# A change to a kernel

A Trainium2 kernel in raw Bass. Each change is traced through the code before it is run; then its result is given, and at the end why.

## The inputs

From the reference program:

~~~python
kernel_name = 'mk_seq_preln_d1_jaxref_r8_11cc29'
~~~

The reference program's inputs, by name, type and shape:

~~~text
L0_attn_x: float32 [4, 256, 512]
L0_attn_in_proj_w: float32 [18560, 512]
L0_attn_conv_w: float32 [10240, 1, 4]
L0_attn_conv_b: float32 [10240]
L0_attn_dt_bias: float32 [128]
L0_attn_A_log: float32 [128]
L0_attn_D: float32 [128]
L0_attn_norm_w: float32 [8192]
L0_attn_out_proj_w: float32 [512, 8192]
L0_ffn_w1: float32 [1792, 512]
L0_ffn_w1_scale: float32 [14, 4]
L0_ffn_w3: float32 [1792, 512]
L0_ffn_w3_scale: float32 [14, 4]
L0_ffn_w2: float32 [512, 1792]
L0_ffn_w2_scale: float32 [4, 14]
~~~

## The kernel

This version passes the check below. Parts that the changes do not touch are left out, as marked.

~~~python
from contextlib import ExitStack
import concourse.bass as bass
from concourse import mybir
F32 = mybir.dt.float32
F32R = mybir.dt.float32r
BF16 = mybir.dt.bfloat16
ALU = mybir.AluOpType
ACT = mybir.ActivationFunctionType
AX = mybir.AxisListType.X
P = 128
B, S, HID = 4, 256, 512
H, HD, N, G, K = 128, 64, 128, 8, 4
INTER = H * HD
TOK = B * S
HALF = TOK // 2
TT = TOK // P
KD = HID // P
TILES = INTER // P
TPG = TILES // G
PAR = K + 3
FF = 1792
FC = 256
# ... lines 23 to 28 left out
class Tally:
    def __init__(self, sem, start, step, window=0):
        self.sem, self.start, self.step, self.win = sem, start, step, window
    def at(self, g, j, n):
        return g * (TPG * self.step + self.win) + j * self.step + (self.start + n)
    def window(self, g, n):
        return g * (TPG * self.step + self.win) + (TPG * self.step + self.start + n)
def over_tiles(eng, step, window):
    with eng.Fori(0, G - 1) as g:
        with eng.Fori(0, TPG // 2 - 1) as p:
            step(g, 2 * p, 0, True, True, True)
            step(g, 2 * p + 1, 1, True, True, True)
        step(g, TPG - 2, 0, True, True, True)
        step(g, TPG - 1, 1, True, True, False)
        window(g, True)
    with eng.Fori(0, TPG // 2 - 1) as p:
        step(G - 1, 2 * p, 0, True, True, True)
        step(G - 1, 2 * p + 1, 1, True, True, True)
    step(G - 1, TPG - 2, 0, True, False, True)
    step(G - 1, TPG - 1, 1, False, False, False)
    window(G - 1, False)
BLOCKS = [(t, kk) for t in range(TT) for kk in range(2)]
LAST_BLOCKS = [(0, 0), (1, 0), (2, 0), (0, 1), (1, 1), (2, 1)] + BLOCKS[6:]
# ... lines 52 to 58 left out
def mamba_ffn(nc, x, win, wdt, par, parbc, dt_bias, a_log, wout, w1, w3, w2, s1, s3, s2, out):
    rows = nc.dram_tensor("rows", (H, 2, PARTS, B, P), BF16, kind="Internal").ap()
    faded = nc.dram_tensor("faded", (H, HALF), F32, kind="Internal").ap()
    with ExitStack() as ctx:
# ... lines 63 to 66 left out
        xhi = sb("xhi", [P, KD, TOK], F32R)
        xlo = sb("xlo", [P, KD, TOK], F32R)
        gated = sb("gated", [P, TPG, TOK])
        resid = sb("resid", [P, TT, HID])
# ... lines 71 to 76 left out
        g_hi = sb("g_hi", [P, 2, 4, P], F32R)
        g_lo = sb("g_lo", [P, 2, 4, P], F32R)
        v = sb("v", [P, 2, HALF])
        hs = sb("hs", [P, 2, TOK])
        gate = sb("gate", [P, 2, TOK])
# ... lines 82 to 90 left out
        sq = sb("sq", [P, HALF])
        after, bias_bc, nega_bc = [sq[:, i * P:(i + 1) * P] for i in range(3)]
        sqacc = sb("sqacc", [P, TOK])
# ... lines 94 to 103 left out
        rg = sb("rg", [P, TT])
# ... lines 105 to 116 left out
        fh = flat[:, 3 * TOK:4 * TOK].rearrange("p (a f) -> p a f", a=4)
        s1_sb, s3_sb, s2_sb = [xdt[:, i, 0:NFC * 8].rearrange("p (c n k) -> p c n k", c=NFC, n=2) for i in range(3)]
        up_hi = [w_hi[:, :, :, :].rearrange("p a b f -> p (a b) f"), wo_hi[:, 0:4, :]]
        up_lo = [w_lo[:, :, :, :].rearrange("p a b f -> p (a b) f"), wo_lo[:, 0:4, :]]
# ... lines 121 to 130 left out
        proj = [bank("proj0"), bank("proj1")]
        decay = [ctx.enter_context(nc.psum_tensor(f"decay{z}", [P, 2 * HALF], F32)) for z in range(2)]
        diff = [decay[0][:, 0:HALF], decay[0][:, HALF:2 * HALF]]
        ypair = ctx.enter_context(nc.psum_tensor("y", [P, 2 * HALF], F32))
        ybank = [ypair[:, 0:HALF], ypair[:, HALF:2 * HALF]]
# ... lines 136 to 146 left out
        n1 = {k: sem(f"norm1_{k}") for k in ("var", "rstd", "x", "turned", "upper", "lower")}
        n2 = {k: sem(f"norm2_{k}") for k in ("var", "rstd", "x", "turned", "upper", "lower")}
# ... lines 149 to 180 left out
        taken = Tally(sem("proj_taken"), 8, 4, 4)
        tap = Tally(sem("tap_done"), 6, 2, 4)
        convs = Tally(sem("conv_inner"), 12, 4, 8)
        tanh = Tally(sem("tanh_done"), 8, 4, 4)
# ... lines 185 to 193 left out
        ysum = Tally(sem("y_summed"), 2, 2)
        gdone = Tally(sem("gated_done"), 2, 2)
        sqs = Tally(sem("squares_done"), 0, 2)
        sacc = Tally(sem("squares_added"), 2, 2)
# ... lines 198 to 204 left out
        zeroed = Tally(sem("squares_zeroed"), 1, 0, 1)
        ghi = Tally(sem("g_upper"), 1, 0, 16)
        glo = Tally(sem("g_lower"), 2, 0, 16)
# ... lines 208 to 214 left out
        f_lod = sem("ffn_w_lower")
        f_gu = sem("ffn_gu_ready")
        f_th = sem("ffn_tanh")
        f_h = sem("ffn_h_quantised")
        f_chain = sem("ffn_vector_chain")
        f_tr = sem("ffn_h_transposed")
        f_hth = sem("ffn_hT_upper")
        f_htl = sem("ffn_hT_lower")
        f_y = sem("ffn_y_ready")
        f_acc = sem("ffn_y_added")
        block = ctx.enter_context(nc.Block())
        def halves(t, h):
# ... lines 227 to 232 stand in the diff
        def _(sp):
            for t in range(0, TT, 2):
                sp.dma_start(resid[:, t, :], x[t * P:(t + 1) * P, :]).then_inc(s_x[t], 16)
            sp.dma_start(wdt_raw, wdt).then_inc(s_wdt, 16)
            sp.dma_start(bias_bc, dt_bias.partition_broadcast(P)).then_inc(s_par, 16)
            def load_pair(n, before):
# ... lines 239 to 244 left out
            def load_rows(t, par_):
                for z in range(2):
                    for head in range(2):
                        first = 32 * (2 * z + head)
                        src = rows[bass.ds(2 * t + head, 1), z, :, :, :]
                        sp.dma_start(row_r[first:first + PARTS, par_, :], src.rearrange("a k b l -> (a k) (b l)"))\
                            .then_inc(s_rowq[par_], 16)
                        sp.dma_start(row_l[first + PARTS:first + PARTS + PARTS * B, par_, :],
                                     src.rearrange("a k b l -> (a k b) l")).then_inc(s_rowq[par_], 16)
            def load_fade(t):
                for head in range(2):
                    sp.dma_start(fade_l[:, head, :], faded[bass.ds(2 * t + head, 1), :]
# ... lines 257 to 274 left out
            def step(g, j, par_, nxt, nxt2, ahead):
# ... lines 276 to 284 left out
            def window(g, nxt):
                if nxt:
                    load_pair(9 * g + 11, split.window(g, 0))
# ... lines 288 to 290 left out
            def load_ffn(c, first):
                for w, src in enumerate((w1, w3, w2)):
                    if not first:
                        sp.wait_ge(f_hid, 3 * c + w - 2)
                        sp.wait_ge(f_lod, 3 * c + w - 2)
# ... lines 296 to 303 left out
            for t in range(TT):
                sp.wait_ge(f_acc, TT * (NFC - 1) + t + 3)
                sp.dma_start(out[t * P:(t + 1) * P, :], resid[:, t, :]).then_inc(s_out, 16)
            sp.wait_ge(s_out, 16 * TT)
        @block.gpsimd
        def _(pool):
            e = nc.gpsimd
            pool.sem_inc(gdone.sem, 2)
            pool.sem_inc(sacc.sem, 2)
            pool.sem_inc(glo.sem, 2)
# ... lines 314 to 342 left out
            e.memset(sqacc[:, :], 0.0).then_inc(zeroed.sem, 1)
            pool.wait_ge(s_wdt_split, 1)
            e.tensor_tensor(wo_lo[:, 0, :], wdt_raw, wo_hi[:, 0, :].bitcast(F32), ALU.subtract)\
                .then_inc(s_wdt_split, 1)
            def split_piece(slot, i, parts):
                pool.wait_ge(upper.sem, parts + (i + 1))
                e.tensor_tensor(w_lo[:, slot, i, :], w_raw[:, i, :],
                                w_hi[:, slot, i, :].bitcast(F32), ALU.subtract).then_inc(split.sem, 1)
# ... lines 351 to 356 left out
            e.tensor_tensor(rem, acum, parts[:, 0, :], ALU.subtract).then_inc(s_rest[0], 1)
            pool.wait_ge(s_rest[0], 1)
            pool.wait_ge(s_part[1], 1)
            e.tensor_tensor(parts[:, 2, :], rem, parts[:, 1, :], ALU.subtract).then_inc(s_part[2], 1)
            split_pair(1, 4)
            def weigh_past(g, j):
                pool.wait_ge(s_fade, (32 * TPG) * g + 32 * j + 32)
                pool.wait_ge(cbd.sem, cbd.at(g, 0, 0))
                pool.wait_ge(yready.sem, yready.at(g, j, 0))
                e.tensor_tensor(M[:, 4:6, :], fade_l[:, :, :], cb[:, 1:2, :].broadcast_to([P, 2, HALF]), ALU.mult)\
                    .then_inc(pdone.sem, 1)
            weigh_past(0, 0)
            def lower(g, i, nxt):
                t, kk = (BLOCKS if nxt else LAST_BLOCKS)[i]
# ... lines 371 to 378 stand in the diff
            def step(g, j, par_, nxt, nxt2, ahead):
                if nxt2:
                    split_pair(par_, split.at(g, j, 0))
                pool.wait_ge(wohi.sem, wohi.at(g, j, 1))
                e.tensor_tensor(wo_lo[:, bass.ds(j, 1), :].rearrange("p a f -> p (a f)"), wo_raw[:, :],
                                wo_hi[:, bass.ds(j, 1), :].rearrange("p a f -> p (a f)").bitcast(F32),
# ... lines 385 to 416 stand in the diff
                    if i == (3 if nxt else 4):
                        pool.wait_ge(rdone.sem, rdone.window(g, 1))
                        e.tensor_tensor(rg[:, :], rg[:, :], minus_half[:, :], ALU.pow).then_inc(rroot.sem, 1)
                    if i in (8, 10) and nxt:
                        split_piece(1, i // 10, split.window(g, 0))
                    if not nxt:
                        if i == 5 or (i > 5 and i % 2 == 0):
                            done = i // 2 - 2
                            roots(n2, TT + done + 1, done + 1, done, 1)
                        if i == 5:
                            pool.wait_ge(s_ffs, 48)
                        if i in (5, 9):
                            dequantise(0, i // 8)
                        if i in (7, 11):
                            ffn_lower(0, 0, i // 8)
                if nxt:
                    weigh_past(g + 1, 0)
                if not nxt:
                    for t in range(TT - 2, TT):
                        roots(n2, TT + t + 1, t + 1, t, 1)
            def dequantise(c, w):
                sc = (s1_sb, s3_sb, s2_sb)[w]
                pool.wait_ge(f_ld[w], 16 * c + 16)
                if w < 2:
                    raw = f_raw[w].rearrange("p k (n f) -> p n k f", n=2)
                    scale = sc[:, bass.ds(c, 1), :, :].rearrange("p a n k -> p (a n) k")
                else:
                    raw = f_raw[w].rearrange("p k (n f) -> p k n f", n=4)
                    scale = sc[:, bass.ds(c, 1), :, :].rearrange("p a k n -> p (a k) n")
                shape = list(raw.shape)
                e.tensor_tensor(raw, raw, scale.unsqueeze(3).broadcast_to(shape), ALU.mult).then_inc(f_deq, 1)
            def ffn_lower(c, par_, w):
                pool.wait_ge(f_hid, 3 * c + w + 1)
                e.tensor_tensor(f_split(up_lo, down_lo, par_, w), f_raw[w],
                                f_split(up_hi, down_hi, par_, w).bitcast(F32), ALU.subtract).then_inc(f_lod, 1)
# ... lines 452 to 460 left out
        def _(act):
            e = nc.scalar
            act.sem_inc(ghi.sem, 1)
            for t in range(1, TT, 2):
                act.dma_start(resid[:, t, :], x[t * P:(t + 1) * P, :]).then_inc(s_x[t], 16)
# ... lines 466 to 468 left out
            def x_upper(n, t):
                act.wait_ge(n["turned"], t + 1)
                e.copy(xhi[:, :, t * P:(t + 1) * P],
                       turned_to(n, t)[:, :].rearrange("p (k f) -> p k f", k=KD)).then_inc(n["upper"], 1)
# ... lines 473 to 486 left out
            for h in range(2):
                act.wait_ge(s_dtp, h + 1)
                e.copy(halves(dt_heads, h), ybank[h][:, :]).then_inc(s_dtc, 1)
# ... lines 490 to 501 left out
            def hs_tanh(dst, h, ntaken):
                act.wait_ge(taken.sem, ntaken)
                e.activation(halves(dst, h), v[:, h, :], ACT.Tanh).then_inc(tanh.sem, 1)
            def gate_tanh(dst, h, nready, banks=proj):
                act.wait_ge(ready.sem, nready)
                e.activation(halves(dst, h), banks[h][:, :], ACT.Tanh, scale=0.5).then_inc(tanh.sem, 1)
# ... lines 508 to 510 left out
            e.activation(dtq, dte, ACT.Tanh, scale=0.5).then_inc(s_th, 1)
            act.wait_ge(s_th, 1)
            e.activation(dte, dte, ACT.Exp, scale=-1.0).then_inc(s_exp, 1)
# ... lines 514 to 519 left out
            for h in range(2):
                e.copy(halves(acum, h), ybank[h][:, :]).then_inc(s_cumread, 1)
# ... lines 522 to 555 left out
            def bounded(g, j, z):
                act.wait_ge(dready.sem, dready.at(g, j, z + 1))
                e.activation(decay[z][:, :], decay[z][:, :], ACT.Relu, scale=-1.0).then_inc(dbound.sem, 1)
            def exponential(g, j, z):
                act.wait_ge(dbound.sem, dbound.at(g, j, z + 1))
                e.activation(decay[z][:, :], decay[z][:, :], ACT.Exp, scale=-1.0).then_inc(edone.sem, 1)
# ... lines 562 to 567 left out
            def g_upper(g, i, nxt):
                t, kk = (BLOCKS if nxt else LAST_BLOCKS)[i]
                if i == 0 and not nxt:
                    act.wait_ge(gdone.sem, gdone.at(g, 4, 0))
                if i == (0 if nxt else 3):
                    act.wait_ge(gdone.sem, gdone.window(g, 0))
                act.wait_ge(gused.sem, gused.window(g, i - 1))
                act.wait_ge(glo.sem, glo.window(g, i - 1))
                e.copy(g_hi[:, i % 2, :, :], gated[:, 4 * kk:4 * kk + 4, t * P:(t + 1) * P]).then_inc(ghi.sem, 1)
            def step(g, j, par_, nxt, nxt2, ahead):
# ... lines 578 to 580 left out
                if nxt2:
# ... lines 582 to 585 left out
                e.activation(wo_raw[:, :], wo_raw[:, :], ACT.Copy,
                             scale=par_sb[:, bass.ds(TPG * g + j, 1), K + 2:K + 3].rearrange("p a b -> p (a b)"))\
# ... lines 588 to 591 left out
                e.copy(wo_hi[:, bass.ds(j, 1), :].rearrange("p a f -> p (a f)"), wo_raw[:, :])\
                    .then_inc(wohi.sem, 1)
                if not nxt2:
                    for i in range(2) if nxt else (2,):
                        g_upper(g, i, False)
                if nxt:
                    act.wait_ge(gdone.sem, gdone.at(g, j, 0))
                    hs_tanh(hs[:, 1 - par_, :], 0, taken.at(g, j, 1))
                if ahead:
                    bounded(g, j + 1, 0)
                if nxt:
                    hs_tanh(hs[:, 1 - par_, :], 1, taken.at(g, j, 2))
                if ahead:
                    bounded(g, j + 1, 1)
                if nxt:
                    gate_tanh(gate[:, 1 - par_, :], 0, ready.at(g, j, 3))
                if ahead:
                    exponential(g, j + 1, 0)
# ... lines 610 to 623 stand in the diff
                    bc_tile(g + 1, 0, ready.window(g, 0), taken.window(g, 0), silu.window(g, 0))
                if nxt:
                    g_upper(g, 0, nxt)
                    g_upper(g, 1, nxt)
                    bc_tile(g + 1, 1, ready.window(g, 0), taken.window(g, 0), silu.window(g, 0),
                            lambda: g_upper(g, 2, nxt))
                for i in range(3 if nxt else 4, 16):
                    g_upper(g, i, nxt)
                    if i == 7 and nxt:
                        upper_pair(1, 9 * g + 11)
                    if not nxt:
                        if i in (6, 10):
# ... lines 636 to 656 stand in the diff
                    act.wait_ge(f_tr, TT * c + t + 3)
                    act.wait_ge(f_y, TT * c + t + 1)
                    e.copy(ht_hi[:, t % 2, :, :], diff[t % 2][:, 0:FC].rearrange("p (a f) -> p a f", a=2))\
                        .then_inc(f_hth, 1)
                for t in range(TT):
                    if t < TT - 1:
                        tanh_half(c, t + 1)
                    elif nxt:
                        tanh_half(c + 1, 0)
# ... lines 666 to 669 left out
                    if first and t in (1, 2):
                        x_upper(n2, TT - 3 + t)
# ... lines 672 to 674 left out
        def _(pe):
            e = nc.tensor
            def three(o, hi_l, lo_l, hi_r, lo_r, first, last):
                e.matmul(o, hi_l, hi_r, start=first, stop=False)
                e.matmul(o, hi_l, lo_r, start=False, stop=False)
                return e.matmul(o, lo_l, hi_r, start=False, stop=last)
# ... lines 681 to 684 left out
            def turn_x(n, t, src):
                pe.wait_ge(n["x"], t + 1)
                ring = 2 if n is n2 else 4
                if t >= ring:
                    pe.wait_ge(n["lower"], t - ring + 1)
                for k in range(KD):
                    mm = e.transpose(turned_to(n, t)[:, k * P:(k + 1) * P], src[:, k * P:(k + 1) * P], ident[:, :])
                mm.then_inc(n["turned"], 1)
# ... lines 693 to 696 left out
            for h in range(2):
                pe.wait_ge(n1["lower"], TT // 2 * (h + 1))
                for k in range(KD):
                    mm = three(ybank[h][:, :], wo_hi[:, 0, k * P:(k + 1) * P], wo_lo[:, 0, k * P:(k + 1) * P],
                               xhi[:, k, h * HALF:(h + 1) * HALF], xlo[:, k, h * HALF:(h + 1) * HALF],
                               k == 0, k == KD - 1)
                mm.then_inc(s_dtp, 1)
            def project(slot, piece, h, nsplit, nfree, banks=proj):
                pe.wait_ge(split.sem, nsplit)
                if nfree is not None:
                    pe.wait_ge(taken.sem, nfree)
                for k in range(KD):
                    mm = three(banks[h][:, :], w_hi[:, slot, piece, k * P:(k + 1) * P],
# ... lines 710 to 712 left out
                mm.then_inc(ready.sem, 1)
# ... lines 714 to 718 left out
            for h in range(2):
                pe.wait_ge(s_dtc, h + 1)
                for c in range(TT // 2):
                    first = h * HALF + c * P
                    mm = e.transpose(dt_turned[h][:, c * P:(c + 1) * P], dt_heads[:, first:first + P], ident[:, :])
                mm.then_inc(s_dtt, 1)
# ... lines 725 to 727 left out
            for c in range(TT):
                mm = e.matmul(ybank[c // 4][:, (c % 4) * P:(c % 4 + 1) * P], dta[:, c * P:(c + 1) * P],
                              upto[:, :], start=True, stop=True)
            mm.then_inc(s_cum, 1)
            for b in range(B):
                mm = e.matmul(misc[:, b * P:(b + 1) * P], after, dta[:, 2 * b * P:(2 * b + 1) * P],
                              start=True, stop=True)
            mm.then_inc(s_cum, 1)
            def cbs(nsilu, first_own, past):
                pe.wait_ge(silu.sem, nsilu)
                for b in range(B):
                    first, second = 2 * b * P, (2 * b + 1) * P
                    cols = slice(b * P, (b + 1) * P)
                    e.matmul(first_own[:, cols], bc[:, 0, first:first + P], bc[:, 1, first:first + P], start=True, stop=True)
                    e.matmul(past[:, cols], bc[:, 0, first:first + P], bc[:, 1, second:second + P], start=True, stop=True)
                    mm = e.matmul(misc[:, cols], bc[:, 0, second:second + P], bc[:, 1, second:second + P], start=True, stop=True)
                mm.then_inc(cbr.sem, 1)
# ... lines 745 to 749 left out
            pe.wait_ge(taken.sem, 4)
            pe.wait_ge(s_fade_s, 1)
            cbs(4, *proj)
            first_unit(7)
            pe.wait_ge(taken.sem, 6)
            def exponents(g, j, par_):
# ... lines 756 to 758 left out
                for z in range(2):
                    for head in range(2):
                        first = 32 * (2 * z + head)
                        mm = e.matmul(decay[z][:, head * HALF:(head + 1) * HALF],
                                      row_l[first:first + PARTS + PARTS * B, par_, :],
                                      row_r[first:first + PARTS + PARTS * B, par_, :], start=True, stop=True)
                    mm.then_inc(dready.sem, 1)
            pe.wait_ge(s_marks, 48)
            pe.wait_ge(s_const, 12)
            exponents(0, 0, 0)
# ... lines 769 to 785 stand in the diff
                    kt = 4 * kk + k
                    e.matmul(o, g_hi[:, i % 2, k, :], wo_hi[:, kt, :], start=first, stop=False)
                    e.matmul(o, g_hi[:, i % 2, k, :], wo_lo[:, kt, :], start=False, stop=False)
                    mm = e.matmul(o, g_lo[:, i % 2, k, :], wo_hi[:, kt, :], start=False, stop=last)
                mm.then_inc(gused.sem, 1)
            def step(g, j, par_, nxt, nxt2, ahead):
                t = hs[:, par_, :]
                def turn():
                    pe.wait_ge(silu.sem, silu.at(g, j, 0))
                    pe.wait_ge(ysum.sem, ysum.at(g, j, 0))
                    pe.wait_ge(oadded.sem, oadded.at(g, 0, 0))
                    for c in range(TT):
                        mm = e.transpose(ypair[:, c * P:(c + 1) * P], t[:, c * P:(c + 1) * P], ident[:, :])
                    mm.then_inc(turned.sem, 1)
                def unit(n):
                    project(1 - par_, n // 2, n % 2, split.at(g, j, n // 2 - 1), taken.at(g, j, n - 1))
                def y():
# ... lines 803 to 805 left out
                    for b in range(B):
                        cols = slice(b * P, (b + 1) * P)
                        for z, part, slot, inputs in ((0, 0, 0, xdt[:, 2 * b, :]), (1, 0, 4, xfade[:, b, :]),
                                                      (1, 1, 2, xdt[:, 2 * b + 1, :])):
                            for head in range(2):
                                mm = e.matmul(
                                    ybank[b // 2][head * HD:(head + 1) * HD,
# ... lines 813 to 815 left out
                        if b % 2:
                            mm.then_inc(yready.sem, 1)
# ... lines 818 to 821 left out
                    unit(1)
                else:
                    out_block(g, 0, False)
                y()
                if ahead:
                    exponents(g, j + 1, 1 - par_)
# ... lines 828 to 833 stand in the diff
                        if n == 2:
                            pe.wait_ge(mdone.sem, mdone.window(g, 0))
                        project(1, n // 2, n % 2, split.window(g, n // 2 - 1), taken.window(g, min(n - 1, 0)),
                                bc_banks[1][n // 2])
                def variances():
                    pe.wait_ge(s_const, 13)
                    pe.wait_ge(sacc.sem, sacc.window(g, 0))
                    for t in range(TT):
                        mm = e.matmul(misc[:, t:t + 1], sqacc[:, t * P:(t + 1) * P], ones[:, :],
                                      start=True, stop=True)
                    mm.then_inc(varr.sem, 1)
                if nxt:
                    variances()
# ... lines 847 to 873 stand in the diff
                pe.wait_ge(f_acc, TT * c + t + 1)
                for k in range(2):
                    mm = three(ybank[t % 2][:, :], ht_hi[:, t % 2, k, :], ht_lo[:, t % 2, k, :],
                               down_hi[par_][:, k, :], down_lo[par_][:, k, :],
                               k == 0, k == 1)
                mm.then_inc(f_y, 1)
            def chunk(c, par_, nxt, first):
                for t in range(TT):
                    if t < TT - 1:
                        gate_up(c, par_, t + 1, first)
                    elif nxt:
                        gate_up(c + 1, 1 - par_, 0, False)
                    if t:
                        down(c, par_, t - 1)
                    elif not first:
                        down(c - 1, 1 - par_, TT - 1)
                    if first and t in (1, 2):
                        pe.wait_ge(f_htl, t + 2)
                        turn_x(n2, TT - 3 + t, hs[:, (TT - 3 + t) % 2, 0:HID])
                    pe.wait_ge(f_h, TT * c + t + 3)
                    pe.wait_ge(f_htl, TT * c + t + 1)
                    if first and t < 4:
                        pe.wait_ge(n2["lower"], t + 5)
                    for k in range(2):
                        mm = e.transpose(diff[t % 2][:, k * P:(k + 1) * P], fh[:, 2 + t % 2, k * P:(k + 1) * P], ident[:, :])
                    mm.then_inc(f_tr, 1)
# ... lines 900 to 903 left out
        def _(dve):
# ... lines 905 to 910 left out
            dve.sem_inc(ysum.sem, 2)
            dve.sem_inc(oadded.sem, 2)
            dve.sem_inc(f_h, 2)
# ... lines 914 to 921 left out
            def x_lower(n, t):
                dve.wait_ge(n["upper"], t + 1)
                cols = slice(t * P, (t + 1) * P)
                e.tensor_tensor(xlo[:, :, cols], turned_to(n, t)[:, :].rearrange("p (k f) -> p k f", k=KD),
                                xhi[:, :, cols].bitcast(F32), ALU.subtract).then_inc(n["lower"], 1)
# ... lines 927 to 940 left out
            e.tensor_scalar(par_sb[:, :, 0:K + 1], par_sb[:, :, 0:K + 1], 0.5, None, ALU.mult).then_inc(s_halved, 1)
            e.tensor_scalar(parbc_sb[:, :, :, :], parbc_sb[:, :, :, :], 0.5, None, ALU.mult).then_inc(s_halved, 1)
            def conv_rest(h, weights, ntap, nconv, between=None, banks=proj):
                dve.wait_ge(tap.sem, ntap)
                dst, src = per_batch(v[:, h, :]), per_batch(banks[h][:, :])
                for d in range(1, K):
                    if d > 1:
                        dve.wait_ge(convs.sem, nconv + (d - 1))
                    e.scalar_tensor_tensor(dst[:, :, d:S], src[:, :, 0:S - d], weights(K - 1 - d),
                                           dst[:, :, d:S], ALU.mult, ALU.add)\
                        .then_inc(taken.sem if d == K - 1 else convs.sem, 1)
# ... lines 952 to 957 left out
            def hs_silu(dst, h, ntanh):
                dve.wait_ge(tanh.sem, ntanh)
                e.scalar_tensor_tensor(halves(dst, h), halves(dst, h), 1.0, v[:, h, :], ALU.add, ALU.mult)\
                    .then_inc(silu.sem, 1)
            def gate_silu(dst, h, ntanh, banks=proj):
                dve.wait_ge(tanh.sem, ntanh)
                e.scalar_tensor_tensor(halves(dst, h), halves(dst, h), 1.0, banks[h][:, :], ALU.add, ALU.mult)\
                    .then_inc(taken.sem, 1)
# ... lines 966 to 972 left out
            for h in range(2):
                dve.wait_ge(s_dtt, h + 1)
                e.tensor_tensor(halves(dtv, h).rearrange("p (t f) -> p t f", t=4),
                                dt_turned[h][:, :].rearrange("p (t f) -> p t f", t=4),
                                bias_bc.unsqueeze(1).broadcast_to([P, 4, H]), ALU.add).then_inc(s_dtv, 1)
            dve.wait_ge(s_exp, 1)
            e.tensor_scalar(dtu, dte, 1.0, None, ALU.add).then_inc(s_u, 1)
# ... lines 980 to 1015 left out
            for h in range(2):
                hs_silu(hs[:, 0, :], h, h + 5)
            gate_silu(gate[:, 0, :], 0, 7, ybank)
            gate_silu(gate[:, 0, :], 1, 8, ybank)
            dve.wait_ge(s_fade_s, 1)
            e.tensor_tensor(fade_s[:, :, :], fade_s[:, :, :],
                            dt[:, :, :].rearrange("p (b z) h -> p z b h", z=2)[:, 0, :, :], ALU.mult)\
                .then_inc(s_fade_dt, 1)
            def weigh_own(g, j, z):
                dve.wait_ge(edone.sem, edone.at(g, j, z + 1))
                dve.wait_ge(yready.sem, yready.at(g, j, 0))
                e.tensor_tensor(M[:, 2 * z:2 * z + 2, :], decay[z][:, :].rearrange("p (a f) -> p a f", a=2),
                                cb[:, 2 * z:2 * z + 1, :].broadcast_to([P, 2, HALF]), ALU.mult)\
# ... lines 1029 to 1032 left out
            def step(g, j, par_, nxt, nxt2, ahead):
                t = TPG * g + j
                y = hs[:, par_, :]
                def times_dt():
# ... lines 1037 to 1039 left out
                    scale = dt[:, :, bass.ds(2 * t, 2)].unsqueeze(3).broadcast_to([P, TT, 2, HD])
                    e.tensor_tensor(xdt[:, :, :].rearrange("p c (a f) -> p c a f", a=2), src, scale, ALU.mult)\
                        .then_inc(xdts.sem, 1)
                    src = ypair[:, :].rearrange("p (b z a f) -> p z b a f", b=B, z=2, a=2)[:, 0, :, :, :]
                    scale = fade_s[:, :, bass.ds(2 * t, 2)].unsqueeze(3).broadcast_to([P, B, 2, HD])
                    e.tensor_tensor(xfade[:, :, :].rearrange("p b (a f) -> p b a f", a=2), src, scale, ALU.mult)\
# ... lines 1046 to 1051 stand in the diff
                              lambda: hs_silu(hs[:, 1 - par_, :], 0, tanh.at(g, j, 1)))
# ... lines 1053 to 1067 stand in the diff
                    for i in range(2):
                        bc_tile(g + 1, i, tap.window(g, 0), convs.window(g, 0), tanh.window(g, 0),
                                bc_banks[1][i])
# ... lines 1071 to 1083 stand in the diff
                    if not nxt:
                        dve.wait_ge(oadded.sem, oadded.window(g, t + 1))
                        moments(t)
                        if t == 0:
                            dve.wait_ge(gdone.sem, gdone.window(g, 0))
                        else:
# ... lines 1090 to 1095 stand in the diff
                if not nxt:
                    x_lower(n2, TT - 3)
            def second_norm(t):
                dve.wait_ge(n2["rstd"], t + 1)
                link(normalise(nbank[t % 2][:, :], t))
                reciprocals(t, nbank[t % 2][:, :], nbank[(t + 1) % 2][:, 0:KD], KD, link)
                if t >= 2:
                    dve.wait_ge(n2["turned"], t - 1)
                requantise(hs[:, t % 2, 0:HID], nbank[t % 2][:, :], t, KD).then_inc(n2["x"], 1)
            def reciprocals(t, src, peak, blocks, link):
                q = qs[:, t % 2, 0:blocks]
                link(e.tensor_reduce(peak, src.rearrange("p (n f) -> p n f", n=blocks), AX, ALU.max,
                                     apply_absolute_value=True))
                link(e.tensor_scalar(q, peak, 1.0 / FP8_MAX, 1e-12, ALU.mult, ALU.add))
                link(e.reciprocal(qr[:, t % 2, 0:blocks], q))
            def requantise(dst, src, t, blocks):
                for n in range(blocks):
                    cols = slice(n * QB, (n + 1) * QB)
# ... lines 1114 to 1120 stand in the diff
                made = [0]
                def chain(ins):
                    made[0] += 1
                    ins.then_inc(f_chain, 1)
                    dve.wait_ge(f_chain, CHAIN * n + made[0])
                dve.wait_ge(f_th, n + 1)
                g2, h = fh[:, t % 2, :], proj[t % 2][:, FC:2 * FC]
                chain(e.scalar_tensor_tensor(g2, g2, 1.0, proj[t % 2][:, 0:FC], ALU.add, ALU.mult))
                chain(e.scalar_tensor_tensor(h, g2, 0.5, h, ALU.mult, ALU.mult))
                reciprocals(t, h, proj[t % 2][:, 0:2], 2, chain)
# ... lines 1131 to 1137 stand in the diff
                e.tensor_tensor(resid[:, t, :], resid[:, t, :], ybank[t % 2][:, :], ALU.add).then_inc(f_acc, 1)
            def chunk(c, par_, nxt, first):
                def h_lower(t):
                    dve.wait_ge(f_hth, TT * c + t + 1)
                    e.tensor_tensor(ht_lo[:, t % 2, :, :], diff[t % 2][:, 0:FC].rearrange("p (a f) -> p a f", a=2),
                                    ht_hi[:, t % 2, :, :].bitcast(F32), ALU.subtract).then_inc(f_htl, 1)
                for t in range(TT):
                    if t < TT - 1:
                        hidden(c, t + 1)
                    elif nxt:
                        hidden(c + 1, 0)
                    if first and t in (1, 2):
                        x_lower(n2, TT - 3 + t)
                    h_lower(t)
                    if first and t == 0:
# ... lines 1153 to 1155 left out
                    elif not first:
# ... lines 1157 to 1160 left out
def kernel(**inputs):
# ... lines 1162 to 1166 left out
    x = a["attn_x"].reshape(TOK, HID)
    w = a["attn_in_proj_w"].reshape(-1, P, KD, P).transpose(0, 3, 2, 1).reshape(-1, P, HID)
    gate, hs, bm, cm = w[:TILES], w[TILES:2 * TILES], w[2 * TILES:2 * TILES + G], w[2 * TILES + G:2 * TILES + 2 * G]
# ... lines 1170 to 1183 left out
    ordered = {
        "x": x, "win": _np.stack(order), "wdt": w[-1], "par": par, "parbc": parbc,
        "dt_bias": a["attn_dt_bias"], "a_log": a["attn_A_log"],
        "wout": a["attn_out_proj_w"].T.reshape(TILES, P, HID),
        "w1": up[0], "w3": up[1], "w2": down,
        "s1": a["ffn_w1_scale"].reshape(NFC, FC // QB, KD), "s3": a["ffn_w3_scale"].reshape(NFC, FC // QB, KD),
# ... lines 1190 to 1201 left out
~~~

## The check

Each version is built for the chip and then run in the instruction-level simulator with its race detector on. The run must end, and the outputs must be finite and agree with the reference within bounds. A version can fail by a data race, a semaphore race, a deadlock, NaN or inf, wrong values, a read of memory that it has not written, or a refusal by the build. The simulator fills memory that was never written with NaN and refuses most reads of bytes that still belong to an earlier tile.

## Change 1, to the kernel above

~~~diff
--- before.py
+++ after.py
@@ -227,6 +227,8 @@
             return t[:, h * HALF:(h + 1) * HALF]
         def turned_to(n, t):
             return diff[t % 2] if n is n2 else xbank[t % 4]
+        def out_bank(t, nxt):
+            return ybank[t % 2] if nxt or t > 2 else (proj[0], proj[1], diff[1])[t]
         def per_batch(ap):
             return ap.rearrange("p (b s) -> p b s", b=2)
         @block.sync
@@ -371,8 +373,10 @@
                 pool.wait_ge(ghi.sem, ghi.window(g, i + 1))
                 if i == 0 and not nxt:
                     pool.wait_ge(gdone.sem, gdone.at(g, 4, 0))
-                if i == (0 if nxt else 3):
+                if i == (0 if nxt else 4):
                     pool.wait_ge(gdone.sem, gdone.window(g, 0))
+                if i == 4 and not nxt:
+                    pool.wait_ge(glo.sem, glo.window(g, 4))
                 pool.wait_ge(gused.sem, gused.window(g, i - 1))
                 e.tensor_tensor(g_lo[:, i % 2, :, :], gated[:, 4 * kk:4 * kk + 4, t * P:(t + 1) * P],
                                 g_hi[:, i % 2, :, :].bitcast(F32), ALU.subtract).then_inc(glo.sem, 1)
@@ -385,32 +389,35 @@
                                 ALU.subtract).then_inc(wolo.sem, 1)
                 if not nxt2:
                     lower(g, 0 if nxt else 2, False)
-                pool.wait_ge(ghi.sem, ghi.at(g, 0, 0))
-                pool.wait_ge(glo.sem, glo.at(g, 0, 0))
-                for h in range(2):
-                    pool.wait_ge(ysum.sem, ysum.at(g, j, h + 1))
-                    pool.wait_ge(taken.sem, taken.at(g, j, 0))
-                    e.tensor_tensor(gated[:, bass.ds(j, 1), h * HALF:(h + 1) * HALF],
-                                    hs[:, par_:par_ + 1, h * HALF:(h + 1) * HALF],
-                                    gate[:, par_:par_ + 1, h * HALF:(h + 1) * HALF], ALU.mult)\
-                        .then_inc(gdone.sem, 1)
+                if nxt:
+                    pool.wait_ge(ghi.sem, ghi.at(g, 0, 0))
+                    pool.wait_ge(glo.sem, glo.at(g, 0, 0))
+                    for h in range(2):
+                        pool.wait_ge(ysum.sem, ysum.at(g, j, h + 1))
+                        pool.wait_ge(taken.sem, taken.at(g, j, 0))
+                        e.tensor_tensor(gated[:, bass.ds(j, 1), h * HALF:(h + 1) * HALF],
+                                        hs[:, par_:par_ + 1, h * HALF:(h + 1) * HALF],
+                                        gate[:, par_:par_ + 1, h * HALF:(h + 1) * HALF], ALU.mult)\
+                            .then_inc(gdone.sem, 1)
                 if ahead:
                     weigh_past(g, j + 1)
                 if nxt and not nxt2:
                     lower(g, 1, False)
                 pool.wait_ge(zeroed.sem, zeroed.at(g, 0, 0))
                 for h in range(2):
-                    if nxt:
+                    square = sq[:, :]
+                    if nxt2:
                         pool.wait_ge(gdone.sem, gdone.at(g, j, h + 1))
                         pool.wait_ge(sacc.sem, sacc.at(g, j, h))
                         pool.sem_inc(s_held_p)
                         one = gated[:, bass.ds(j, 1), h * HALF:(h + 1) * HALF].rearrange("p a f -> p (a f)")
-                        e.tensor_tensor(sq[:, :], one, one, ALU.mult).then_inc(sqs.sem, 1)
+                        e.tensor_tensor(square, one, one, ALU.mult).then_inc(sqs.sem, 1)
+                    else:
+                        square = halves(gate[:, par_, :], h)
+                        pool.wait_ge(sacc.sem, sacc.at(g, j, h))
                     pool.wait_ge(sqs.sem, sqs.at(g, j, h + 1))
-                    e.tensor_tensor(halves(sqacc, h), halves(sqacc, h), sq[:, :], ALU.add)\
+                    e.tensor_tensor(halves(sqacc, h), halves(sqacc, h), square, ALU.add)\
                         .then_inc(sacc.sem, 1)
-                    if not nxt and h == 0:
-                        lower(g, 3, False)
             def window(g, nxt):
                 for i in range(0 if nxt else 4, 16):
                     lower(g, i, nxt)
@@ -610,14 +617,13 @@
                     exponential(g, j + 1, 1)
                 if nxt:
                     gate_tanh(gate[:, 1 - par_, :], 1, ready.at(g, j, 4))
-                if not nxt:
+                if not nxt2:
                     for h in range(2):
                         act.wait_ge(gdone.sem, gdone.at(g, j, h + 1))
-                        act.wait_ge(sacc.sem, sacc.at(g, j, h))
-                        e.activation(sq[:, :], gated[:, bass.ds(j, 1), h * HALF:(h + 1) * HALF]
+                        e.activation(halves(gate[:, par_, :], h), gated[:, bass.ds(j, 1), h * HALF:(h + 1) * HALF]
                                      .rearrange("p a f -> p (a f)"), ACT.Square).then_inc(sqs.sem, 1)
-                        if h == 0:
-                            g_upper(g, 3, False)
+                if not nxt:
+                    g_upper(g, 3, False)
             def window(g, nxt):
                 if nxt:
                     act.wait_ge(yready.sem, yready.window(g, 0))
@@ -636,21 +642,22 @@
                             weights_upper(0, 0, i // 8)
                         if i >= 7 and i % 2:
                             x_upper(n2, (i - 7) // 2)
+                        if i == 15:
+                            tanh_half(0, 0)
                 if nxt:
                     decays(g + 1, 0)
                 if not nxt:
                     x_upper(n2, TT - 3)
+            def tanh_half(c, t):
+                act.wait_ge(f_gu, TT * c + t + 1)
+                act.wait_ge(f_h, TT * c + t + 1)
+                e.activation(fh[:, t % 2, :], proj[t % 2][:, 0:FC], ACT.Tanh, scale=0.5).then_inc(f_th, 1)
             def weights_upper(c, par_, w):
                 act.wait_ge(f_deq, 3 * c + w + 1)
                 e.copy(f_split(up_hi, down_hi, par_, w), f_raw[w]).then_inc(f_hid, 1)
             over_tiles(act, step, window)
             act.wait_ge(gused.sem, gused.window(G - 1, 2 * TT))
             act.wait_ge(glo.sem, glo.window(G - 1, 16))
-            def tanh_half(c, t):
-                act.wait_ge(f_gu, TT * c + t + 1)
-                act.wait_ge(f_h, TT * c + t + 1)
-                e.activation(fh[:, t % 2, :], proj[t % 2][:, 0:FC], ACT.Tanh, scale=0.5).then_inc(f_th, 1)
-            tanh_half(0, 0)
             weights_upper(0, 0, 2)
             def chunk(c, par_, nxt, first):
                 def h_upper(t):
@@ -769,17 +776,17 @@
             pe.wait_ge(taken.sem, 8)
             def out_block(g, i, nxt):
                 t, kk = (BLOCKS if nxt else LAST_BLOCKS)[i]
-                o = (proj if t < 2 and not nxt else ybank)[t % 2][:, :]
+                o = out_bank(t, nxt)[:, :]
                 if i == (0 if nxt else 3):
                     pe.wait_ge(wolo.sem, wolo.window(g, 0))
                 elif i == 0:
                     pe.wait_ge(wolo.sem, wolo.at(g, 4, 0))
-                if i == (0 if nxt else 2):
-                    pe.wait_ge(ysum.sem, ysum.window(g, 0))
+                if i == (0 if nxt else 6):
+                    pe.wait_ge((ysum if nxt else gdone).sem, (ysum if nxt else gdone).window(g, 0))
                 if i < 2 and not nxt:
                     pe.wait_ge(taken.sem, taken.at(g, TPG - 1, i - 1))
                 pe.wait_ge(glo.sem, glo.window(g, i + 1))
-                if kk == 0 and t >= (2 if nxt else 4):
+                if kk == 0 and t >= (2 if nxt else 5):
                     pe.wait_ge(oadded.sem, oadded.window(g, t - 1))
                 for k in range(4):
                     first, last = kk == 0 and k == 0, kk == 1 and k == 3
@@ -828,6 +835,16 @@
                 if nxt:
                     unit(2)
                     unit(3)
+            def gate_up(c, par_, t, first):
+                pe.wait_ge(f_lod, 3 * c + 2)
+                pe.wait_ge(f_h, TT * c + t + 1)
+                if first:
+                    pe.wait_ge(n2["lower"], t + 1)
+                for k in range(KD):
+                    mm = three(proj[t % 2][:, :],
+                               xhi[:, k, t * P:(t + 1) * P], xlo[:, k, t * P:(t + 1) * P],
+                               up_hi[par_][:, k, :], up_lo[par_][:, k, :], k == 0, k == KD - 1)
+                mm.then_inc(f_gu, 1)
             def window(g, nxt):
                 if nxt:
                     for n in range(4):
@@ -847,27 +864,19 @@
                 for i in range(0 if nxt else 1, 16):
                     t, kk = (BLOCKS if nxt else LAST_BLOCKS)[i]
                     out_block(g, i, nxt)
-                    if i == 3 and not nxt:
+                    if i == 2 and not nxt:
                         variances()
+                    if i == 14 and not nxt:
+                        gate_up(0, 0, 0, True)
                     if i == 9 and nxt:
                         pe.wait_ge(rdone.sem, rdone.window(g, 1))
                         cbs(silu.window(g, 4), *diff)
-                    if not nxt and kk and t >= 2:
-                        turn_x(n2, t - 2, hs[:, t % 2, 0:HID])
+                    if not nxt and (i == 6 or i > 6 and kk):
+                        done = 0 if i == 6 else t - 2
+                        turn_x(n2, done, hs[:, done % 2, 0:HID])
                     if i == 13 and nxt:
                         exponents(g + 1, 0, 0)
             over_tiles(pe, step, window)
-            def gate_up(c, par_, t, first):
-                pe.wait_ge(f_lod, 3 * c + 2)
-                pe.wait_ge(f_h, TT * c + t + 1)
-                if first:
-                    pe.wait_ge(n2["lower"], t + 1)
-                for k in range(KD):
-                    mm = three(proj[t % 2][:, :],
-                               xhi[:, k, t * P:(t + 1) * P], xlo[:, k, t * P:(t + 1) * P],
-                               up_hi[par_][:, k, :], up_lo[par_][:, k, :], k == 0, k == KD - 1)
-                mm.then_inc(f_gu, 1)
-            gate_up(0, 0, 0, True)
             def down(c, par_, t):
                 pe.wait_ge(f_lod, 3 * c + 3)
                 pe.wait_ge(f_htl, TT * c + t + 3)
@@ -1046,6 +1055,10 @@
                         .then_inc(xdts.sem, 1)
                 w = tile_weights(t + 1)
                 times_dt()
+                if not nxt:
+                    gate_silu(gate[:, par_, :], 1, tanh.at(g, j, 0))
+                    dve.wait_ge(ghi.sem, ghi.at(g, 0, 0))
+                    dve.wait_ge(glo.sem, glo.at(g, 0, 0))
                 if nxt:
                     conv_rest(0, w, tap.at(g, j, 1), convs.at(g, j, 0))
                     conv_rest(1, w, tap.at(g, j, 2), convs.at(g, j, 2),
@@ -1053,15 +1066,29 @@
                 own = tile_weights(t)
                 for h in range(2):
                     dve.wait_ge(yready.sem, yready.at(g, j, h + 1))
-                    e.scalar_tensor_tensor(halves(y, h), halves(y, h), own(K + 1), ybank[h][:, :],
-                                           ALU.mult, ALU.add).then_inc(ysum.sem, 1)
+                    e.scalar_tensor_tensor(halves(y, h) if nxt else ybank[h][:, :], halves(y, h), own(K + 1),
+                                           ybank[h][:, :], ALU.mult, ALU.add).then_inc(ysum.sem, 1)
+                    if not nxt:
+                        dve.wait_ge(ysum.sem, ysum.at(g, j, h + 1))
+                        dve.wait_ge(taken.sem, taken.at(g, j, 0))
+                        e.tensor_tensor(gated[:, bass.ds(j, 1), h * HALF:(h + 1) * HALF],
+                                        ybank[h][:, :].unsqueeze(1),
+                                        gate[:, par_:par_ + 1, h * HALF:(h + 1) * HALF], ALU.mult)\
+                            .then_inc(gdone.sem, 1)
+                if not nxt:
+                    dve.wait_ge(ghi.sem, ghi.window(g, 4))
+                    dve.wait_ge(glo.sem, glo.window(g, 3))
+                    dve.wait_ge(gdone.sem, gdone.window(g, 0))
+                    t3, kk3 = LAST_BLOCKS[3]
+                    e.tensor_tensor(g_lo[:, 1, :, :], gated[:, 4 * kk3:4 * kk3 + 4, t3 * P:(t3 + 1) * P],
+                                    g_hi[:, 1, :, :].bitcast(F32), ALU.subtract).then_inc(glo.sem, 1)
                 if nxt:
                     hs_silu(hs[:, 1 - par_, :], 1, tanh.at(g, j, 2))
                     gate_silu(gate[:, 1 - par_, :], 0, tanh.at(g, j, 3))
                 if ahead:
                     weigh_own(g, j + 1, 0)
                     weigh_own(g, j + 1, 1)
-                if nxt:
+                if nxt2:
                     gate_silu(gate[:, 1 - par_, :], 1, tanh.at(g, j, 4))
             def window(g, nxt):
                 if nxt:
@@ -1071,13 +1098,15 @@
                 dve.wait_ge(varr.sem, varr.window(g, 1))
                 e.tensor_scalar(rg[:, :], misc[:, 0:TT], 1.0 / (TPG * P), 4.0 * EPS, ALU.mult, ALU.add)\
                     .then_inc(rdone.sem, 1)
-                e.memset(sqacc[:, :], 0.0).then_inc(zeroed.sem, 1)
+                if nxt:
+                    e.memset(sqacc[:, :], 0.0).then_inc(zeroed.sem, 1)
                 dve.wait_ge(rroot.sem, rroot.window(g, 1))
                 for t in range(TT):
                     done = (BLOCKS if nxt else LAST_BLOCKS).index((t, 1)) + 1
                     dve.wait_ge(gused.sem, gused.window(g, done))
                     dve.wait_ge(oadded.sem, oadded.window(g, t - 1))
-                    e.scalar_tensor_tensor(resid[:, t, :], (proj if t < 2 and not nxt else ybank)[t % 2][:, :], rg[:, t:t + 1], resid[:, t, :],
+                    e.scalar_tensor_tensor(resid[:, t, :], out_bank(t, nxt)[:, :], rg[:, t:t + 1],
+                                           resid[:, t, :],
                                            ALU.mult, ALU.add).then_inc(oadded.sem, 1)
                     if t == 3 and nxt:
                         cbs_kept(cbr.window(g, 1), diff)
@@ -1090,6 +1119,8 @@
                             second_norm(t - 1)
                         if t >= 3:
                             x_lower(n2, t - 3)
+                        if t == TT - 2:
+                            hidden(0, 0)
                 if nxt:
                     weigh_own(g + 1, 0, 0)
                     weigh_own(g + 1, 0, 1)
@@ -1114,7 +1145,6 @@
                     ins = e.tensor_scalar(dst[:, cols], src[:, cols], qr[:, t % 2, n:n + 1], qs[:, t % 2, n:n + 1],
                                           ALU.mult, ALU.mult)
                 return ins
-            over_tiles(dve, step, window)
             CHAIN = 5
             def hidden(c, t):
                 n = TT * c + t
@@ -1131,7 +1161,7 @@
                 dve.wait_ge(f_tr, n + 1)
                 requantise(fh[:, 2 + t % 2, :], h, t, 2).then_inc(f_h, 1)
                 assert made[0] == CHAIN
-            hidden(0, 0)
+            over_tiles(dve, step, window)
             def add_y(c, t):
                 dve.wait_ge(f_y, TT * c + t + 3)
                 dve.wait_ge(f_acc, TT * c + t + 2)
~~~

### Trace

1. Hunks in order.
 - Helper `out_bank`: last-window tiles t=0,1,2 go to proj[0], proj[1], diff[1]; the rest to `ybank[t % 2]`.
 - Pool `lower`: the gdone wait moves from i=3 to 4, with a new glo wait at 4.
 - Pool `step`: `gated` product only if nxt; squares only if nxt2, else read from `gate`; `lower(g, 3)` dropped.
 - ACT `step`: squares for j=6,7 of the last group go into `gate`; g_upper 3 follows them.
 - ACT window: `tanh_half(0, 0)` at i=15.
 - PE `out_block`: bank, ysum/gdone wait and oadded threshold. `gate_up` moves to i=14, variances to i=2, turn_x(0) to i=6.
 - DVE `step`: late gate_silu, y sum in `ybank`, own `gated` product, block 3 of g_lo.
 - DVE window: no last memset, `hidden(0, 0)` at t=6.

2. Which steps have nxt2 False? `over_tiles` gives only (G-1, 6) with nxt True and (G-1, 7) with nxt False. DVE step 6 skips gate_silu 1, and step 7 runs it on gate[:, 1] with `tanh.at(g, 7, 0)` = `tanh.at(g, 6, 4)`. Slot and count match. `taken` reaches 36g+36 there. PE block 0 wants 36g+35 (gate_silu 0, in step 6) and block 1 wants 36g+36, so proj[1] is not overwritten early. PE's y() precedes block 1, and DVE reaches gate_silu without waiting for block 1. No cycle.

3. Does DVE step 7 write legal operands? `scalar_tensor_tensor` reads hs (SBUF) and ybank (PSUM), and writes the same fp32 ybank element for element. The product reads `ybank[h].unsqueeze(1)` [128,1,512] and gate [128,1,512], out gated [128,1,512]. Each has one PSUM tensor input, within the Trainium skill's PSUM page limit of one, and the first's PSUM write is 4-byte. Between them stand `ysum.at(g, j, h + 1)` and `taken.at(g, j, 0)`, so both read-after-write pairs on this engine are waited.

4. Are gdone increments from two engines ordered? Pool makes those of tile 6, DVE those of tile 7. DVE first waits yready for tile 7. y() consumes M[:, 4:6], produced by weigh_past(g, 7), which Pool issues after both tile-6 products. The exact wait is in omitted lines 803-805, but those matmuls need that data in the passing code too. The order chain is product 6, weigh_past, pdone, y(), yready, DVE. ACT's squares of tile 7 wait 1 and 2 past the tile-7 base.

5. Squares in `gate`. At j=6, par_=0, ACT overwrites gate[:, 0] half h after `gdone.at(g, 6, h+1)`, so Pool's read is over. The next gate_tanh writes slot 1, and step 7 has none. At j=7 it overwrites slot 1 after DVE's product. Pool reads with `sqs.at(g, j, h+1)` and keeps `sacc.at(g, j, h)` for sqacc. sqs changes owner at j=6: ACT's increment follows gdone of tile 6, which Pool issues after its j=5 squares. The dropped ACT sacc wait guarded `sq`, which is no longer written there. The count of `s_held_p` drops; no printed line waits for it.

6. g_lo block 3. glo starts at 2, so with B=16g, `glo.window(g, n)` = B+18·0+2+n taken as window offset. Corrected: step is 0, so the value is 16g+2+n. Pool lowers 0 and 1 in step 6 and 2 in step 7, giving 16g+5. DVE waits `glo.window(g, 3)` = 16g+5 and raises to 16g+6; Pool's block 4 waits `glo.window(g, 4)` = 16g+6. The increments form one chain. Does DVE overwrite g_lo[:, 1] while PE block 1 reads it? It waits `ghi.window(g, 4)`, raised by g_upper 3, which waited `gused.window(g, 2)`, blocks 0 and 1 used. ACT's rewrite of g_hi[:, 1] for block 5 waits `glo.window(g, 4)`. Closed. Gated tiles 4..7 are covered by DVE's gdone.window wait.

7. Progress around it. ACT step 7: g_upper 2 needs block 0 used, which PE does before y(). Squares need DVE's products. g_upper 3 needs block 1, which PE does after y() with taken met. Block 2 needs Pool lower 2, at the start of Pool step 7. Variances need sacc, hence ACT squares, hence DVE products: none needs block 3. DVE then supplies block 3, and PE proceeds. Pool block 4, then rdone from DVE, which needs variances only.

8. Bank diff[1] (second half of decay[0]) for t=2. Block 2 follows y() of tile 7, whose M[:, 0:2] came from decay[0], so weigh_own has read it. The next writer is turn_x(1) at i=7, which waits `n["x"]` ≥ 2. second_norm(1) runs in DVE iteration t=2, after the resid add that reads diff[1] and the `oadded.window(g, t + 1)` wait. Does variances' misc share it? `cbs(..., *diff)` fills diff and misc together, so they differ. nbank likewise coexists with turned_to diff data in the passing loop.

9. ybank reuse. First writer is i=6, (3,0) into ybank[1], after `gdone.window` = all tile-7 products, the last readers of both halves. (4,0) takes ybank[0]. (5,0) waits `oadded.window(g, 4)`, so t=3 is added; (6,0) waits 5, (7,0) waits 6. The threshold 5 fits because t=3 and 4 have no predecessor there.

10. turn_x order: i=6→0, 7→1, 9→2, 11→3, 13→4, 15→5. turn_x(0) needs second_norm(0) at t=1: block index of (1,1) is 4, done, and roots(0) comes at Pool i=5, which needs gused 4. turn_x(4) needs x ≥ 5 at DVE t=5 (12 blocks) and lower ≥ 3, x_lower(2) in that same iteration. Both are reachable before i=14.

11. FFN start. PE gate_up after block 14 waits f_lod ≥ 2 (Pool i=7, 11) and n2 lower ≥ 1 (DVE t=3, past the proj[0] read of t=0). ACT at i=15 does x_upper(4), then tanh, needing f_gu only. DVE t=6 needs 15 or fewer blocks for resid? (6,1) is i=13, so 14; then second_norm(5), x_lower(3) with x_upper(3) at ACT i=13, and hidden(0,0) on f_th. PE's turn_x(5) needs x=6, already made. x_upper(5) follows. No loop. qs slot 0 is reused by second_norm(6) after a requantise on the same queue with link waits between. fh is carved from `flat` in omitted lines; tanh comes after y() and after f_gu, and slot-0 weights in w_hi do not touch wo_hi.

12. Definitions: gate_up, tanh_half and hidden now stand before their `over_tiles` calls. The last memset raised zeroed beyond G; Pool needs only g+1 = 8, made of 1 plus 7.

13. No fault remains in the printed lines. The riskiest new access is block 2 in diff[1] against turn_x(1), closed by `pe.wait_ge(n["x"], t + 1)`; the shared glo count is closed by `glo.window(g, 4)`. The forecast is a pass, with residual risk in the omitted aliases.

Verdict before the run: it passes the check (chance of passing: 82 in 100).

### Result

The version passed the check.

## Why change 1 passed

A near version failed with a semaphore race:

~~~text
SemaphoreRace: Pool (I-1346) increments semaphore 189:g_lower from 118 to 119 and is not ordered after PE (I-4602)'s wait for it >= 118, which can be met by DVE (I-7052) (incremented it to 118) and also by this update: on hardware the wait may pass after either.
~~~

From that version to this one:

~~~diff
--- before.py
+++ after.py
@@ -374,6 +374,8 @@
                 if i == 0 and not nxt:
                     pool.wait_ge(gdone.sem, gdone.at(g, 4, 0))
-                if i == (0 if nxt else 3):
+                if i == (0 if nxt else 4):
                     pool.wait_ge(gdone.sem, gdone.window(g, 0))
+                if i == 4 and not nxt:
+                    pool.wait_ge(glo.sem, glo.window(g, 4))
                 pool.wait_ge(gused.sem, gused.window(g, i - 1))
                 e.tensor_tensor(g_lo[:, i % 2, :, :], gated[:, 4 * kk:4 * kk + 4, t * P:(t + 1) * P],
~~~

The riskiest point is `glo`. Pool's `lower(g, 3, False)` is gone, and DVE now writes block 3 of `g_lo`, so two engines raise one semaphore. In the last group `glo.window(7, n)` is 7·16 + 2 + n = 114 + n. Pool's blocks 0 to 2 bring it to 117. DVE waits `glo.window(g, 3)` = 117 and raises it to 118; Pool's block 4 makes 119. PE's block 3 waits `glo.window(g, i + 1)` = 118.

The near version lacked `pool.wait_ge(glo.sem, glo.window(g, 4))`. Its Pool block 4 waited for `ghi.window(g, 5)` and `gused.window(g, 3)`. ACT's block 4 copy waits for `gused.window(g, 3)` and `glo.window(g, 3)`, so none of these requires DVE's block 3. Pool's increment could meet PE's wait for 118 before DVE had written `g_lo[:, 1, :, :]`; the message names this Pool increment, DVE's increment and PE's wait.

The added wait admits Pool only at 118, after DVE's increment. On DVE's side, `glo.window(g, 3)` holds it behind Pool's block 2. The rule behind the message, where all increments are of 1: an increment that a `>=` wait did not count must be ordered after that wait or after the increments that the wait counted. The same diff moves Pool's `gdone` wait from i = 3 to 4, because Pool's window starts at 4; no message reports that line alone, and it was not run separately. The simulator pass settles nothing about the chip.

The trace in hindsight. The forecast was right. Step 6 decided it: it followed `glo` through Pool's three increments to 16g+5, DVE's to 16g+6 and Pool's wait `glo.window(g, 4)`; with g = 7 these are 117 and 118, and 118 is the count that the message names for DVE's increment and PE's wait. A statement in step 11 is false, without effect on the verdict: it says that `fh` is carved from `flat` in omitted lines, but `fh = flat[:, 3 * TOK:4 * TOK]` is printed; only the definition of `flat` and its other views are left out. Step 4 leaned on the left-out wait before `y()`, and step 11 on what else shares `flat` and on the slots of the FFN weights; step 13 says so for the aliases. The pass settles those doubts for the simulator only: no race, deadlock or wrong value arose from the reused `diff[1]`, `ybank` or `gate`.

To carry over. When one block of a shared counted sequence moves to another engine, check that the new owner's increment is ordered after the preceding increments or after the waits for their counts, and that the old owner's next increment is ordered after the new owner's increment or after the waits for its count; a wait for the count, as here, is one way. Check too whether a wait tied to the moved block's index is still reached.
